# A change to a kernel

A Trainium2 kernel in raw Bass. Each change is traced through the code before it is run; then its result is given, and at the end why.

## The inputs

From the reference program:

~~~python
kernel_name = 'mk_perceiver_d1_seqx_r2_53ed5f'
~~~

The reference program's inputs, by name, type and shape:

~~~text
x: float32 [8, 64, 512]
ctx_1024: float32 [8, 1601, 512]
L0_xattn_Wq: float32 [512, 512]
L0_xattn_bq: float32 [512]
L0_xattn_Wk: float32 [512, 512]
L0_xattn_bk: float32 [512]
L0_xattn_Wv: float32 [512, 512]
L0_xattn_bv: float32 [512]
L0_xattn_Wo: float32 [512, 512]
L0_xattn_bo: float32 [512]
L0_attn_Wl: float32 [512, 512]
L0_attn_Wr: float32 [512, 512]
L0_attn_att_l: float32 [1, 64]
L0_attn_att_r: float32 [1, 64]
L0_attn_Wf: float32 [512, 512]
L0_attn_ln_gamma: float32 [512]
L0_attn_ln_beta: float32 [512]
L0_ffn_router_w: float32 [8, 512]
L0_ffn_router_b: float32 [8]
L0_ffn_w1: float32 [8, 4096, 512]
L0_ffn_b1: float32 [8, 4096]
L0_ffn_w2: float32 [8, 512, 2048]
L0_ffn_b2: float32 [8, 512]
~~~

## The kernel

This version passes the check below. Parts that the changes do not touch are left out, as marked.

~~~python
import concourse.bass as bass
from concourse import mybir
from contextlib import ExitStack
F32 = mybir.dt.float32
I32 = mybir.dt.int32
U32 = mybir.dt.uint32
ALU = mybir.AluOpType
ACT = mybir.ActivationFunctionType
AX = mybir.AxisListType
P = 128
B, S, D = 8, 64, 512
KEYS = 1601
TOK = B * S
T = TOK // P
KD = D // P
JF = KEYS // P
REST = KEYS - JF * P
J = JF + 1
H, HD = 8, 64
E, FF = 8, 2048
M2 = FF // P
W = 64
CH_MAX = 2 * TOK // W + E
PAIRS = B // 2
NC = (KEYS + 511) // 512
NCOLS = [min(512, KEYS - n * 512) for n in range(NC)]
PIECES = 4
SCALE = 1.0 / float(D / 16) ** 0.5
EPS = 1e-5
LOWEST = -3.0e38
class Order:
    def __init__(self, eng, sem, base=0):
        self.eng, self.sem, self.base, self.n = eng, sem, base, 0
    def step(self, ins):
        self.n += 1
        ins.then_inc(self.sem, 1)
        return self.n
    def settle(self, n=None):
        self.eng.wait_ge(self.sem, self.base + (self.n if n is None else n))
    def link(self, ins):
        self.step(ins)
        self.settle()
def perceiver_layer(nc, x, ctx_in, ctxT_in_, wq, bq, wk, bk, wv, bv, wo, bo, wl, wr, att_l, att_r, wf, gamma, beta,
                    rw, rb, w1, b1, w2, b2, out):
    es = ExitStack()
    def sem(name):
        return es.enter_context(nc.semaphore(name))
# ... lines 48 to 54 stand in the diff
        base_i = es.enter_context(nc.sbuf_tensor("base_i", [P, E + 1], I32))
        dest_i = es.enter_context(nc.sbuf_tensor("dest_i", [P, 2, T], I32))
        rows_in = nc.dram_tensor("rows_in", [(CH_MAX + 2) * W, D], F32, kind="Internal").ap()
        rows_out = nc.dram_tensor("rows_out", [(CH_MAX + 2) * W, D], F32, kind="Internal").ap()
        def area(start, *shape):
# ... lines 60 to 66 stand in the diff
            names = "abcd"[:len(shape)]
            return v.rearrange(f"p ({' '.join(names)}) -> p {' '.join(names)}",
                               **dict(zip(names[1:], shape[1:])))
        W1A, W2A, W1B = 0, NW1, NW1 + NW2
        w1buf = [area(W1A, PIECES, 2, KD, 512), area(W1B, PIECES, 2, KD, 512)]
        w2buf = area(W2A, M2, D)
        NT = 2 * KD * KEYS
# ... lines 74 to 141 stand in the diff
        cnt, chs, basef = take(E), take(E), take(E + 1)
        cmp7, cmp9 = take(E, 7), take(E + 1, E)
        endC = at
        at = shared
        b1_s = [take(PIECES, 512) for _ in range(2)]
        cols = take(D)
        b2_s = [cols[0:W, :], take(D)[0:W, :]]
        yrow = cols[W:P, :]
        xg = take(D)[0:W, :]
        xgT = take(KD, W)
        glu = [xn[:, 2, :], take(512)]
# ... lines 153 to 162 stand in the diff
        ctxT_in = [sem(f"ctxT_in{n}") for n in range(NC)]
        ctx_in_s = sem("ctx_in")
# ... lines 165 to 189 stand in the diff
        zero_ok, filled = sem("zero_ok"), sem("filled")
        scattered = sem("scattered")
        w1_in = [[sem(f"w1_in{i}_{n}") for n in range(PIECES)] for i in range(2)]
        w2_in = [sem(f"w2_in{n}") for n in range(2)]
        bias_in = [sem(f"bias_in{i}") for i in range(2)]
# ... lines 195 to 200 left out
        passed = {e.engine: sem(f"passed_{n}") for n, e in (("pe", nc.tensor), ("pool", nc.gpsimd), ("dve", nc.vector))}
        block = es.enter_context(nc.Block())
        def hold(eng, sem_, value):
            eng.wait_ge(sem_, value)
            eng.sem_inc(passed[eng.engine], 1)
        def chunk_range(eng, e):
            lo = eng.value_load(base_i[0:1, bass.ds(e, 1)], min_val=0, max_val=CH_MAX - 1)
            hi = eng.value_load(base_i[0:1, bass.ds(e + 1, 1)], min_val=1, max_val=CH_MAX)
            return lo, hi
# ... lines 210 to 216 stand in the diff
                o_ = n * 2 * KD * 512
                w_ = 2 * KD * NCOLS[n]
                sp.dma_start(ctxT[n].rearrange("p a k c -> p (a k c)"),
                             ctxT_in_[bass.ds(i, 1), :, o_:o_ + w_].rearrange("o p c -> (o p) c")).then_inc(ctxT_in[n], 16)
            def load_rows(i):
                for a_ in range(2):
                    rows = ctx_in[bass.ds(i * 2 + a_, 1), :, :].rearrange("o k d -> (o k) d")
                    sp.dma_start(ctx[a_][:, 0:JF, :],
                                 rows[0:JF * P, :].rearrange("(p j) d -> p j d", j=JF)).then_inc(ctx_in_s, 16)
# ... lines 226 to 234 stand in the diff
                    sp.wait_ge(sc_done, i * NC + (n + 1 - NC))
                    load_turned(i, n)
                sp.wait_ge(av_done, i)
                load_rows(i)
            def load_biases(e, r):
                for a_ in range(2):
                    sp.dma_start(b1_s[r][a_ * W:(a_ + 1) * W, :, :].rearrange("p q c -> p (q c)"),
                                 b1[bass.ds(e, 1), a_, :].rearrange("o c -> (o c)").partition_broadcast(W)).then_inc(bias_in[r], 16)
                sp.dma_start(b2_s[r], b2[bass.ds(e, 1), :].rearrange("o c -> (o c)").partition_broadcast(W)).then_inc(bias_in[r], 16)
# ... lines 244 to 251 left out
                                 w2[bass.ds(e, 1), :, n * (NW2 // 2):(n + 1) * (NW2 // 2)].rearrange("o p c -> (o p) c"))\
                      .then_inc(w2_in[n], 16)
            sp.wait_ge(av_done, PAIRS)
# ... lines 255 to 266 stand in the diff
                    _, hi = chunk_range(sp, ep * 2 + r)
                    sp.wait_ge(down_done, hi)
                    load_down(ep * 2 + (r + 1))
                    sp.wait_ge(yrow_ok, hi)
                    load_biases(ep * 2 + (r + 2), r)
                    load_weights(ep * 2 + (r + 2), r)
            _, hi = chunk_range(sp, E - 2)
            sp.wait_ge(down_done, hi)
# ... lines 275 to 280 left out
        def _(pool):
# ... lines 282 to 301 left out
            o.link(g.affine_select(out=place, in_=place, compare_op=ALU.not_equal, fill=1.0, base=-S,
                                   pattern=[[-1, S]], channel_multiplier=1))
            for i in range(2):
# ... lines 305 to 344 stand in the diff
            for k in range(2):
                for t in range(T):
                    pool.indirect_dma_start(
                        out=rows_in, out_offset=bass.IndirectOffsetOnAxis(ap=dest_i[:, k, t:t + 1].bitcast(U32), axis=0),
                        in_=xn[:, t, :], in_offset=None).then_inc(scattered, 16)
            pool.wait_ge(gate_ok, 1)
            pool.wait_ge(scattered, 16 * 2 * T)
# ... lines 352 to 363 left out
            for t in range(T):
                for k in range(2):
                    pool.indirect_dma_start(
                        out=got[:, k, t, :], out_offset=None, in_=rows_out,
                        in_offset=bass.IndirectOffsetOnAxis(ap=dest_i[:, k, t:t + 1].bitcast(U32), axis=0)).then_inc(got_in[t], 16)
        @block.scalar
        def _(act):
            a = nc.scalar
            for dst, src in ((bq_s, bq), (bk_s, bk), (bv_s, bv)):
                act.dma_start(dst, src).then_inc(small_in, 16)
            act.dma_start(rw_s, rw).then_inc(small_in, 16)
            act.dma_start(bo_s, bo.partition_broadcast(P)).then_inc(wide_in, 16)
# ... lines 376 to 381 stand in the diff
                             ACT.Copy).then_inc(xnT_ok, 1)
            act.wait_ge(small_in, 16 * 7)
            for m in range(KD):
                act.wait_ge(q_done, m + 1)
                a.activation(qT[:, m, :], bank[(0, 1, 6, 7)[m]][:, :], ACT.Identity,
                             bias=bq_s[:, m:m + 1]).then_inc(qT_ok, 1)
            for m in range(KD):
                act.wait_ge(qk_done, m + 1)
# ... lines 390 to 433 stand in the diff
                for u in range(2):
                    act.wait_ge(lin_ok, c * 2 + (u + 1))
                    a.activation(glu[u], glu[u], ACT.Silu).then_inc(silu_ok, 1)
                    act.wait_ge(hidt_done, c * 2 + (u + 1))
                    a.activation(hidT[:, u, :, :], bank[5 + u][:, :].rearrange("p (c n) -> p c n", c=4),
                                 ACT.Copy).then_inc(hidT_ok, 1)
        @block.tensor
        def _(pe):
            mm = nc.tensor.matmul
            def tr(dst, src, n=P):
                return nc.tensor.transpose(dst, src, ident[0:n, 0:n])
            def blocks(dst, lhs, rhs):
                for k in range(KD):
                    ins = mm(dst, lhs(k), rhs(k), start=(k == 0), stop=(k == KD - 1))
                return ins
            pe.wait_ge(const_ok, 1)
            for t in range(T):
                pe.wait_ge(xn_ok, t + 1)
                for k in range(KD):
                    ins = tr(bank[2 + t][:, k * P:(k + 1) * P], xn[:, t, k * P:(k + 1) * P])
# ... lines 454 to 462 left out
                    .then_inc(qk_done, 1)
            for t in range(T):
                ins = blocks(bank[0][:, t:t + 1], lambda k: qT[:, k, t * P:(t + 1) * P], lambda k: bk_s[:, k:k + 1])
# ... lines 466 to 558 stand in the diff
                mm(bank[5][:, t * E:(t + 1) * E], below, both[:, t, :], start=True, stop=(t == 0))
                for u in range(t):
                    mm(bank[5][:, t * E:(t + 1) * E], ones, both[:, u, :], start=False, stop=(u == t - 1))
            for t in range(T):
                ins = mm(bank[5][:, T * E:(T + 1) * E], ones, both[:, t, :], start=(t == 0), stop=(t == T - 1))
            ins.then_inc(rank_done, 1)
            def turn_rows(n):
                hold(pe, xg_in, n)
                for k in range(KD):
                    ins = tr(bank[7][:, k * W:(k + 1) * W], xg[:, k * P:(k + 1) * P], W)
                ins.then_inc(xgt_done, 1)
            def up(r, q):
                for k in range(KD):
                    for a_ in range(2):
                        ins = mm(bank[q][a_ * W:(a_ + 1) * W, :], xgT[:, k, :], w1buf[r][:, q, a_, k, :],
# ... lines 574 to 607 left out
                            down(1, n)
        @block.vector
# ... lines 610 to 711 stand in the diff
            o.link(v.tensor_tensor(lg, bank[4][:, 0:T * E].rearrange("p (t e) -> p t e", t=T), wideT(rb_s), ALU.add))
            def pick(src, best, hot):
# ... lines 714 to 775 left out
def kernel(**inputs):
# ... lines 777 to 785 left out
    b1 = a["L0_ffn_b1"].reshape(E, 2, 2, 2, 512)
# ... lines 787 to 810 left out
    ins, args = {}, []
    for name, arr in arrays.items():
        arr = np.ascontiguousarray(arr)
        ins[f"in_{name}"] = arr
        args.append(nc.dram_tensor(f"in_{name}", arr.shape, mybir.dt.from_np(arr.dtype), kind="ExternalInput").ap())
    args.append(nc.dram_tensor("out", (TOK, D), F32, kind="ExternalOutput").ap())
# ... lines 817 to 819 left out
~~~

## The check

Each version is built for the chip and then run in the instruction-level simulator with its race detector on. The run must end, and the outputs must be finite and agree with the reference within bounds. A version can fail by a data race, a semaphore race, a deadlock, NaN or inf, wrong values, a read of memory that it has not written, or a refusal by the build. The simulator fills memory that was never written with NaN and refuses most reads of bytes that still belong to an earlier tile.

## Change 1, to the kernel above

~~~diff
--- before.py
+++ after.py
@@ -48,7 +48,7 @@
     with es:
         NW1 = M2 * 2 * KD * P
         NW2 = M2 * D
-        NARENA = 53100
+        NARENA = 53184
         arena = es.enter_context(nc.sbuf_tensor("arena", [P, NARENA], F32))
         psum = es.enter_context(nc.psum_tensor("psum", [P, 8 * 512], F32))
         bank = [psum[:, i * 512:(i + 1) * 512] for i in range(8)]
@@ -60,7 +60,7 @@
             n = 1
             for s in shape:
                 n *= s
-            assert start + n <= NARENA
+            assert start + n <= NARENA, start + n
             v = arena[:, start:start + n]
             if len(shape) == 1:
                 return v
@@ -74,68 +74,54 @@
         NCTX = J * D
         ctxT = [area(n * 2 * KD * 512, 2, KD, NCOLS[n]) for n in range(NC)]
         ctx = [area(NT + i * NCTX, J, D) for i in range(2)]
-        at = NT
-        wq_s = area(at, KD, D)
-        wk_s = area(at + KD * D, KD, D)
-        xnT = area(at + 2 * KD * D, KD, TOK)
-        qT = area(at + 3 * KD * D, KD, TOK)
-        NB = KD * D
-        att_tmp = area(W1B, 4, 512)
-        assert NT + 2 * NCTX <= W1B + 2048
-        at = W1B + 2048
-        wv_s, wo_s, wl_s, wr_s, wf_s = (area(at + i * NB, KD, D) for i in range(5))
-        aT = area(at + 5 * NB, KD, TOK)
-        qkT = area(at + 6 * NB, KD, TOK)
-        vT = qkT
-        hT = aT
-        fr = wv_s.rearrange("p k d -> p (k d)").rearrange("p (t d) -> p t d", t=T)
-        hsT = vT
-        xT = hT
-        assert 7 * NB + 2048 <= NW1
-        at = W1B + NW1
+        at = NT + 2 * NCTX
         def take(*shape):
             nonlocal at
-            v = area(at, *shape)
             n = 1
-            for s in shape:
-                n *= s
+            for d_ in shape:
+                n *= d_
             at += n
-            return v
+            return area(at - n, *shape)
+        wv_s, wo_s, wl_s, wr_s, wf_s = (take(KD, D) for _ in range(5))
+        wq_s, wk_s, xnT, qT = wl_s, wr_s, wf_s, wo_s
+        qkT = take(KD, TOK)
+        x2T = qkT
+        pr = take(KEYS)
+        bo_s = pr[:, 0:D]
+        ao = take(D)
+        place = take(S)
+        same = take(P)
+        zeros = take(P)
+        assert at <= W1B + NW1, at
+        at = W1B + NW1
         xres = take(T, D)
         xn = take(T, D)
-        h_nat = xn
         ident = take(P)
-        ones = take(P)
-        same = take(P)
-        below = take(P)
-        place = take(S)
-        bq_s, bk_s, bv_s = take(KD), take(KD), take(KD)
-        iota = take(E)
-        over = take(7)
-        tri = take(E + 1, E)
-        rb_s = take(E)
-        rw_s = take(KD, E)
-        attl_s, attr_s = take(HD), take(HD)
-        stats, mv, rstd = take(T, 6), take(T, 2), take(T)
-        half = take(1)
         gate = take(2, T)
         shared = at
-        pr = take(KEYS)
-        prT = take(J, P)
+        gamma_s, beta_s = take(D), take(D)
         qp = take(KD, P)
-        ao = take(D)
+        v_nat, vT, h_nat, hT, fr, att_p = take(D), take(KD, P), take(D), take(KD, P), take(D), take(D)
+        wide = [take(D) for _ in range(2)]
+        yn, hsT = v_nat, vT
+        aT = hT
+        ones = take(P)
+        below = take(P)
+        bq_s, bk_s, bv_s = take(KD), take(KD), take(KD)
+        iota, over, tri = take(E), take(7), take(E + 1, E)
+        rb_s, rw_s = take(E), take(KD, E)
+        attl_s, attr_s = take(HD), take(HD)
+        stats, mv, rstd, half = take(T, 6), take(T, 2), take(T), take(1)
         bkq = take(T)
         bkq1, mx, mxr, nb, den, rec = (take(1) for _ in range(6))
-        bo_s = take(D)
-        zeros = take(D)
+        sl, sr, slm, srx = take(H), take(H), take(H), take(2)
+        lg = take(T, E)
+        over_prT = at
+        prT = take(J, P)
         endB = at
-        at = shared
-        lk = [take(D) for _ in range(2)]
-        spread = [take(2, H, S) for _ in range(1)][0]
-        gamma_s, beta_s = take(D), take(D)
-        sl, sr, slm, srx = take(T, H), take(T, H), take(T, H), take(2)
-        mxl = take(P)
-        lg, eq, cand, oh1, oh2, lg2, both, rank = (take(T, E) for _ in range(8))
+        at = over_prT
+        mxl = wide[0][:, 0:P]
+        eq, cand, oh1, oh2, lg2, both, rank = (take(T, E) for _ in range(7))
         top = take(2, T)
         idx, ew, wsum = take(T), take(T), take(T)
         dst_f = take(2, T)
@@ -153,10 +139,9 @@
         hid = [xn[:, 3, :], take(512)]
         hidT = xn[:, 0:2, :].rearrange("p u (c n) -> p u c n", c=4)
         endD = at
-        print("SBUF floats", endB, endC, endD)
         assert max(endB, endC, endD) <= NARENA, (endB, endC, endD)
         got = area(W1A, 2, T, D)
-        x_in = sem("x_in")
+        x_in = [sem(f"x_in{t}") for t in range(T)]
         wqk_in = sem("wqk_in")
         small_in = sem("small_in")
         wide_in = sem("wide_in")
@@ -165,25 +150,25 @@
         wc_in = sem("wc_in")
         const_ok = sem("const_ok")
         p_order, v_order, a_order = sem("p_order"), sem("v_order"), sem("a_order")
-        rstd_ok = sem("rstd_ok")
-        var_ok = sem("var_ok")
-        xn_ok = sem("xn_ok")
-        xb_ok = sem("xb_ok")
+        var_ok = [sem(f"var{n}_ok") for n in range(4)]
+        rstd_ok = [sem(f"rstd{n}_ok") for n in range(4)]
+        xn_ok, xb_ok = sem("xn_ok"), sem("xb_ok")
         xt_done, xnT_ok = sem("xt_done"), sem("xnT_ok")
         q_done, qT_ok = sem("q_done"), sem("qT_ok")
         qk_done, qkT_ok = sem("qk_done"), sem("qkT_ok")
         bkq_done, bkq_ok = sem("bkq_done"), sem("bkq_ok")
         qp_ok, sc_done, row_order, nb_ok, exp_ok = sem("qp_ok"), sem("sc_done"), sem("row_order"), sem("nb_ok"), sem("exp_ok")
-        prt_done, prt_act, prt_dve = sem("prt_done"), sem("prt_act"), sem("prt_dve")
+        prt_done, prT_ok = sem("prt_done"), sem("prT_ok")
         av_done, rec_ok, ao_ok, at_done, aT_ok = sem("av_done"), sem("rec_ok"), sem("ao_ok"), sem("at_done"), sem("aT_ok")
-        v_done, vT_ok = sem("v_done"), sem("vT_ok")
+        v_done, v_ok, vt_done, vT_ok = sem("v_done"), sem("v_ok"), sem("vt_done"), sem("vT_ok")
         o_done, x1_ok = sem("o_done"), sem("x1_ok")
         h_ok, ht_done, hT_ok = sem("h_ok"), sem("ht_done"), sem("hT_ok")
-        f_done, fr_ok = sem("f_done"), sem("fr_ok")
-        srs_ok, srT_done, mxl_ok, srm_done = sem("srs_ok"), sem("srT_done"), sem("mxl_ok"), sem("srm_done")
+        fl_done, fr_done, fr_ok = sem("fl_done"), sem("fr_done"), sem("fr_ok")
+        side_order, sr_ok, srT_done, mxl_ok, srm_done = sem("side_order"), sem("sr_ok"), sem("srT_done"), sem("mxl_ok"), sem("srm_done")
         spread_ok, st_done, arg_ok, pexp_ok = sem("spread_ok"), sem("st_done"), sem("arg_ok"), sem("pexp_ok")
         pden_done, pn_ok, hs_done, hsT_ok = sem("pden_done"), sem("pn_ok"), sem("hs_done"), sem("hsT_ok")
-        wf_done, yn_ok, x2_ok = sem("wf_done"), sem("yn_ok"), sem("x2_ok")
+        wf_done, yn_ok, g_order, x2_ok = sem("wf_done"), sem("yn_ok"), sem("g_order"), sem("x2_ok")
+        n_order = sem("n_order")
         xn2_ok, x2t_done, xT_ok = sem("xn2_ok"), sem("x2t_done"), sem("xT_ok")
         lg_done, top_ok, ew_ok, hot_ok, rank_done = sem("lg_done"), sem("top_ok"), sem("ew_ok"), sem("hot_ok"), sem("rank_done")
         base_ok, dest_ok, gate_ok = sem("base_ok"), sem("dest_ok"), sem("gate_ok")
@@ -210,7 +195,7 @@
         @block.sync
         def _(sp):
             for t in range(T):
-                sp.dma_start(xres[:, t, :], x[t * P:(t + 1) * P, :]).then_inc(x_in, 16)
+                sp.dma_start(xres[:, t, :], x[t * P:(t + 1) * P, :]).then_inc(x_in[t], 16)
             sp.dma_start(wq_s, wq).then_inc(wqk_in, 16)
             sp.dma_start(wk_s, wk).then_inc(wqk_in, 16)
             def load_turned(i, n):
@@ -226,9 +211,10 @@
                     sp.dma_start(ctx[a_][0:REST, JF, :], rows[JF * P:KEYS, :]).then_inc(ctx_in_s, 16)
             for n in range(NC):
                 load_turned(0, n)
+            load_rows(0)
+            sp.dma_start(wv_s, wv).then_inc(wc_in, 16)
             sp.wait_ge(bkq_done, 1)
-            load_rows(0)
-            for src, dst in ((wv, wv_s), (wo, wo_s), (wl, wl_s), (wr, wr_s), (wf, wf_s)):
+            for src, dst in ((wo, wo_s), (wl, wl_s), (wr, wr_s), (wf, wf_s)):
                 sp.dma_start(dst, src).then_inc(wc_in, 16)
             with sp.Fori(1, PAIRS) as i:
                 for n in range(NC):
@@ -255,12 +241,7 @@
             load_weights(0, 0)
             load_down(0)
             sp.wait_ge(lg_done, T)
-            sp.wait_ge(pn_ok, T)
             load_weights(1, 1)
-            sp.wait_ge(gate_ok, 1)
-            sp.wait_ge(scattered, 16 * 2 * T)
-            load_biases(0, 0)
-            load_biases(1, 1)
             sp.wait_ge(base_ok, 1)
             with sp.Fori(0, E // 2 - 1) as ep:
                 for r in range(2):
@@ -305,40 +286,47 @@
                 o.link(g.memset(same[i * S:(i + 1) * S, i * S:(i + 1) * S], 1.0))
             for e in range(1, E + 1):
                 o.link(g.memset(tri[:, e, 0:e], 1.0))
-            o.settle()
             g.memset(zeros, 0.0).then_inc(const_ok, 1)
-            pool.wait_ge(const_ok, 1)
-            for n in range((CH_MAX + 2) * W // P):
-                pool.dma_start(rows_in[n * P:(n + 1) * P, :], zeros).then_inc(filled, 16)
-                pool.dma_start(rows_out[n * P:(n + 1) * P, :], zeros).then_inc(filled, 16)
-            def layer_rstd(n):
-                pool.wait_ge(var_ok, n + 1)
-                g.tensor_tensor(rstd[:, n % T:n % T + 1], mv[:, n % T, 1:2], half, ALU.pow).then_inc(rstd_ok, 1)
+            def layer_rstd(kind, n, col):
+                pool.wait_ge(var_ok[kind], n + 1)
+                g.tensor_tensor(rstd[:, col:col + 1], mv[:, col, 1:2], half, ALU.pow).then_inc(rstd_ok[kind], 1)
             for n in range(T):
-                layer_rstd(n)
+                layer_rstd(0, n, n)
             pool.wait_ge(wide_in, 16)
             for t in range(T):
                 pool.wait_ge(xn_ok, t + 1)
                 g.tensor_tensor(xres[:, t, :], xres[:, t, :], bo_s, ALU.add).then_inc(xb_ok, 1)
             def queries(i):
                 g.tensor_copy(qp, qkT[:, :, bass.ds(i * P, P)]).then_inc(qp_ok, 1)
+            def tile_rows(ap, t):
+                return ap[:, bass.ds(t, 1), :].rearrange("p o d -> p (o d)")
+            def tile_c(t, more):
+                layer_rstd(1, t, 1)
+                if more:
+                    pool.wait_ge(sc_done, t * NC + 2 * NC)
+                    queries(t + 2)
+                layer_rstd(2, t, 2)
+                og = Order(pool, g_order, t * 2)
+                pool.wait_ge(yn_ok, t + 1)
+                og.link(g.tensor_tensor(yn, yn, gamma_s, ALU.mult))
+                og.link(g.tensor_tensor(yn, yn, beta_s, ALU.add))
+                rows = tile_rows(xres, t)
+                g.tensor_tensor(rows, rows, yn, ALU.add).then_inc(x2_ok, 1)
+                layer_rstd(3, t, 3)
             pool.wait_ge(qkT_ok, KD)
             queries(0)
-            with pool.Fori(1, PAIRS) as i:
-                pool.wait_ge(sc_done, i * NC)
-                queries(i)
-            for n in range(T, 3 * T):
-                layer_rstd(n)
-            for t in range(T):
-                pool.wait_ge(yn_ok, t + 1)
-                if t == 0:
-                    pool.wait_ge(wide_in, 48)
-                buf = xn[:, t, :]
-                o.link(g.tensor_tensor(buf, buf, gamma_s, ALU.mult))
-                o.link(g.tensor_tensor(buf, buf, beta_s, ALU.add))
-                g.tensor_tensor(xres[:, t, :], xres[:, t, :], buf, ALU.add).then_inc(x2_ok, 1)
-            for n in range(3 * T, 4 * T):
-                layer_rstd(n)
+            pool.wait_ge(sc_done, NC)
+            queries(1)
+            pool.wait_ge(wide_in, 48)
+            with pool.Fori(0, PAIRS - 2) as t:
+                tile_c(t, True)
+            tile_c(PAIRS - 2, False)
+            pool.wait_ge(const_ok, 1)
+            wide_zeros = zeros.unsqueeze(1).to_broadcast([P, KD, P])
+            for n in range((CH_MAX + 2) * W // P):
+                for table in (rows_in, rows_out):
+                    pool.dma_start(table[n * P:(n + 1) * P, :].rearrange("p (k c) -> p k c", k=KD), wide_zeros).then_inc(filled, 16)
+            tile_c(PAIRS - 1, False)
             pool.wait_ge(filled, 32 * ((CH_MAX + 2) * W // P))
             pool.wait_ge(dest_ok, 1)
             pool.wait_ge(xn2_ok, T)
@@ -376,6 +364,8 @@
             act.dma_start(rb_s, rb.partition_broadcast(P)).then_inc(small_in, 16)
             act.dma_start(attl_s, att_l.partition_broadcast(P)).then_inc(small_in, 16)
             act.dma_start(attr_s, att_r.partition_broadcast(P)).then_inc(small_in, 16)
+            act.dma_start(gamma_s, gamma.partition_broadcast(P)).then_inc(wide_in, 16)
+            act.dma_start(beta_s, beta.partition_broadcast(P)).then_inc(wide_in, 16)
             for t in range(T):
                 act.wait_ge(xt_done, t + 1)
                 a.activation(xnT[:, :, t * P:(t + 1) * P], bank[2 + t][:, :].rearrange("p (k c) -> p k c", k=KD),
@@ -390,44 +380,62 @@
                 a.activation(qkT[:, m, :], bank[2 + m][:, :], ACT.Copy).then_inc(qkT_ok, 1)
             act.wait_ge(bkq_done, 1)
             a.activation(bkq, bank[0][:, 0:T], ACT.Copy).then_inc(bkq_ok, 1)
-            with act.Fori(0, PAIRS) as i:
+            def wide_exp(i):
                 act.wait_ge(nb_ok, i + 1)
                 a.activation(pr, psum[:, 0:KEYS], ACT.Exp, bias=nb, scale=SCALE, accum_out=den).then_inc(exp_ok, 1)
-                for n in (0, 2):
+            def turned_exps(i):
+                for n in range(NC):
                     act.wait_ge(prt_done, i * NC + (n + 1))
-                    a.activation(prT[:, 4 * n:4 * n + 4, :], bank[4][:, :].rearrange("p (j c) -> p j c", j=4),
-                                 ACT.Copy).then_inc(prt_act, 1)
-                act.wait_ge(at_done, i + 1)
-                a.activation(aT[:, :, bass.ds(i * P, P)], bank[7][:, :].rearrange("p (k c) -> p k c", k=KD),
-                             ACT.Copy).then_inc(aT_ok, 1)
-            act.wait_ge(aT_ok, PAIRS)
-            act.dma_start(gamma_s, gamma.partition_broadcast(P)).then_inc(wide_in, 16)
-            act.dma_start(beta_s, beta.partition_broadcast(P)).then_inc(wide_in, 16)
-            for m in range(KD):
-                act.wait_ge(v_done, m + 1)
-                a.activation(vT[:, m, :], bank[m][:, :], ACT.Identity, bias=bv_s[:, m:m + 1]).then_inc(vT_ok, 1)
-            for t in range(T):
-                act.wait_ge(ht_done, t + 1)
-                a.activation(hT[:, :, t * P:(t + 1) * P], bank[t][:, :].rearrange("p (k c) -> p k c", k=KD),
-                             ACT.Copy).then_inc(hT_ok, 1)
-            for t in range(T):
-                act.wait_ge(f_done, 2 * t + 2)
-                a.activation(fr[:, t, :], bank[t][:, :], ACT.Copy).then_inc(fr_ok, 1)
-            for t in range(T):
+                    if n < NC - 1:
+                        ins = a.activation(prT[:, 4 * n:4 * n + 4, :], bank[n].rearrange("p (j c) -> p j c", j=4), ACT.Copy)
+                    else:
+                        ins = a.activation(prT[0:REST, JF, :], bank[n][0:REST, 0:P], ACT.Copy)
+                    ins.then_inc(prT_ok, 1)
+            def turned(dst, src, done, n, ok):
+                act.wait_ge(done, n)
+                a.activation(dst, src.rearrange("p (k c) -> p k c", k=KD), ACT.Copy).then_inc(ok, 1)
+            def values(t):
+                act.wait_ge(v_done, t + 1)
+                a.activation(v_nat, bank[5], ACT.Copy).then_inc(v_ok, 1)
+                act.wait_ge(vt_done, t + 1)
+                for k in range(KD):
+                    ins = a.activation(vT[:, k, :], bank[6][:, k * P:(k + 1) * P], ACT.Identity, bias=bv_s[:, k:k + 1])
+                ins.then_inc(vT_ok, 1)
+                turned(hT, bank[5], ht_done, t + 1, hT_ok)
+            def right_side(t):
+                act.wait_ge(fr_done, t + 1)
+                a.activation(fr, bank[7], ACT.Copy).then_inc(fr_ok, 1)
+            def heads(t):
                 act.wait_ge(arg_ok, t + 1)
-                a.activation(att_tmp[:, t, :], att_tmp[:, t, :], ACT.Exp).then_inc(pexp_ok, 1)
-            for t in range(T):
-                for b2_ in range(2):
-                    act.wait_ge(hs_done, 2 * t + b2_ + 1)
-                    a.activation(hsT[:, :, t * P + b2_ * S:t * P + (b2_ + 1) * S],
-                                 bank[4 + 2 * (t % 2) + b2_][:, 0:KD * S].rearrange("p (k c) -> p k c", k=KD),
-                                 ACT.Copy).then_inc(hsT_ok, 1)
-            for t in range(T):
-                act.wait_ge(x2t_done, t + 1)
-                a.activation(xT[:, :, t * P:(t + 1) * P], bank[t][:, :].rearrange("p (k c) -> p k c", k=KD),
-                             ACT.Copy).then_inc(xT_ok, 1)
+                a.activation(att_p, att_p, ACT.Exp).then_inc(pexp_ok, 1)
+                act.wait_ge(hs_done, t + 1)
+                for b_ in range(2):
+                    ins = a.activation(hsT[:, :, b_ * S:(b_ + 1) * S], bank[6 + b_][:, 0:KD * S].rearrange("p (k c) -> p k c", k=KD), ACT.Copy)
+                ins.then_inc(hsT_ok, 1)
+            wide_exp(0)
+            turned_exps(0)
+            turned(aT, bank[0], at_done, 1, aT_ok)
+            with act.Fori(1, PAIRS) as i:
+                values(i - 1)
+                wide_exp(i)
+                right_side(i - 1)
+                turned_exps(i)
+                heads(i - 1)
+                turned(aT, bank[0], at_done, i + 1, aT_ok)
+            values(PAIRS - 1)
+            right_side(PAIRS - 1)
+            heads(PAIRS - 1)
+            for t in range(T):
+                turned(x2T[:, :, t * P:(t + 1) * P], bank[(0, 1, 2, 3)[t]], x2t_done, t + 1, xT_ok)
             act.wait_ge(top_ok, 1)
             a.activation(ew, ew, ACT.Exp).then_inc(ew_ok, 1)
+            act.wait_ge(gate_ok, 1)
+            act.wait_ge(scattered, 16 * 2 * T)
+            for e in range(2):
+                for a_ in range(2):
+                    act.dma_start(b1_s[e][a_ * W:(a_ + 1) * W, :, :].rearrange("p q c -> p (q c)"),
+                                  b1[e, a_, :].partition_broadcast(W)).then_inc(bias_in[e], 16)
+                act.dma_start(b2_s[e], b2[e, :].partition_broadcast(W)).then_inc(bias_in[e], 16)
             act.wait_ge(base_ok, 1)
             total = act.value_load(base_i[0:1, E:E + 1], min_val=1, max_val=CH_MAX)
             with act.Fori(0, total) as c:
@@ -466,93 +474,109 @@
             ins.then_inc(bkq_done, 1)
             pe.wait_ge(qkT_ok, KD)
             pe.wait_ge(bkq_ok, 1)
-            with pe.Fori(0, PAIRS) as i:
-                hold(pe, qp_ok, i + 1)
-                for n in range(NC):
-                    hold(pe, ctxT_in[n], i * 16 + 16)
-                    for k in range(KD):
-                        for a_ in range(2):
-                            ins = mm(psum[a_ * S:(a_ + 1) * S, n * 512:n * 512 + NCOLS[n]], qp[:, k, a_ * S:(a_ + 1) * S],
-                                     ctxT[n][:, a_, k, :], start=(k == 0), stop=(k == KD - 1))
-                    ins.then_inc(sc_done, 1)
+            def scores(i, n):
+                hold(pe, ctxT_in[n], i * 16 + 16)
+                for k in range(KD):
+                    for a_ in range(2):
+                        ins = mm(psum[a_ * S:(a_ + 1) * S, n * 512:n * 512 + NCOLS[n]], qp[:, k, a_ * S:(a_ + 1) * S],
+                                 ctxT[n][:, a_, k, :], start=(k == 0), stop=(k == KD - 1))
+                ins.then_inc(sc_done, 1)
+            def turn_exps(i):
                 hold(pe, exp_ok, i + 1)
                 for n in range(NC):
-                    if n >= 2:
-                        hold(pe, (prt_act, prt_dve)[n % 2], i * 2 + 1)
                     for j in range(4 * n, min(4 * n + 4, J)):
                         w_ = REST if j == JF else P
-                        ins = tr(bank[4 + n % 2][0:w_, (j % 4) * P:(j % 4 + 1) * P], pr[:, j * P:j * P + w_])
+                        ins = tr(bank[n][0:w_, (j % 4) * P:(j % 4 + 1) * P], pr[:, j * P:j * P + w_])
                     ins.then_inc(prt_done, 1)
-                hold(pe, ctx_in_s, i * 64 + 64)
-                for j in range(J):
+            def weigh(i, js):
+                for j in js:
+                    if j == 0:
+                        hold(pe, ctx_in_s, i * 64 + 64)
                     if j % 4 == 0:
-                        n = j // 4
-                        hold(pe, (prt_act, prt_dve)[n % 2], i * 2 + (n // 2 + 1))
+                        hold(pe, prT_ok, i * NC + (j // 4 + 1))
                     w_ = REST if j == JF else P
                     for a_ in range(2):
-                        ins = mm(bank[6][a_ * S:(a_ + 1) * S, :], prT[0:w_, j, a_ * S:(a_ + 1) * S], ctx[a_][0:w_, j, :],
+                        ins = mm(bank[4][a_ * S:(a_ + 1) * S, :], prT[0:w_, j, a_ * S:(a_ + 1) * S], ctx[a_][0:w_, j, :],
                                  start=(j == 0), stop=(j == J - 1))
-                ins.then_inc(av_done, 1)
-                hold(pe, ao_ok, i + 1)
+                    if j == J - 1:
+                        ins.then_inc(av_done, 1)
+            def turn(dst, src, ok, n, done):
+                hold(pe, ok, n)
                 for k in range(KD):
-                    ins = tr(bank[7][:, k * P:(k + 1) * P], ao[:, k * P:(k + 1) * P])
-                ins.then_inc(at_done, 1)
-            pe.wait_ge(aT_ok, PAIRS)
+                    ins = tr(dst[:, k * P:(k + 1) * P], src[:, k * P:(k + 1) * P])
+                ins.then_inc(done, 1)
+            def project(dst, lhsT, w_, ok, n, done):
+                hold(pe, ok, n)
+                blocks(dst, lambda k: lhsT[:, k, :], lambda k: w_[:, k, :]).then_inc(done, 1)
+            def step_bc(i, b, c):
+                t = i - 1
+                if b:
+                    hold(pe, qp_ok, i + 1)
+                    scores(i, 0)
+                if c:
+                    project(bank[5], aT, wv_s, aT_ok, t + 1, v_done)
+                if b:
+                    scores(i, 1)
+                if c:
+                    turn(bank[6], v_nat, v_ok, t + 1, vt_done)
+                if b:
+                    scores(i, 2)
+                if c:
+                    project(bank[7], vT, wo_s, vT_ok, t + 1, o_done)
+                if b:
+                    scores(i, 3)
+                if c:
+                    turn(bank[5], h_nat, h_ok, t + 1, ht_done)
+                    project(bank[6], hT, wl_s, hT_ok, t + 1, fl_done)
+                    blocks(bank[7], lambda k: hT[:, k, :], lambda k: wr_s[:, k, :]).then_inc(fr_done, 1)
+                if b:
+                    turn_exps(i)
+                if c:
+                    hold(pe, sr_ok, t + 1)
+                    tr(bank[5][0:H, 0:P], sr).then_inc(srT_done, 1)
+                if b:
+                    weigh(i, range(0, 2))
+                if c:
+                    hold(pe, mxl_ok, t + 1)
+                    mm(bank[5][:, 256:256 + H], mxl[0:H, :], ident[0:H, 0:H], start=True, stop=True).then_inc(srm_done, 1)
+                if b:
+                    weigh(i, range(2, 5))
+                if c:
+                    hold(pe, spread_ok, t + 1)
+                    for n in range(2):
+                        ins = mm(bank[6 + n], same, wide[n], start=True, stop=True)
+                    ins.then_inc(st_done, 1)
+                if b:
+                    weigh(i, range(5, 8))
+                if c:
+                    hold(pe, pexp_ok, t + 1)
+                    mm(bank[5], same, att_p, start=True, stop=True).then_inc(pden_done, 1)
+                if b:
+                    weigh(i, range(8, 10))
+                if c:
+                    hold(pe, pn_ok, t + 1)
+                    for h in range(H):
+                        for b_ in range(2):
+                            q = (h % 2) * HD
+                            ins = mm(bank[6 + b_][q:q + HD, (h // 2) * S:(h // 2 + 1) * S],
+                                     fr[b_ * S:(b_ + 1) * S, h * HD:(h + 1) * HD],
+                                     att_p[b_ * S:(b_ + 1) * S, h * S:(h + 1) * S], start=True, stop=True)
+                    ins.then_inc(hs_done, 1)
+                if b:
+                    weigh(i, range(10, J))
+                if c:
+                    project(bank[5], hsT, wf_s, hsT_ok, t + 1, wf_done)
+                if b:
+                    turn(bank[0], ao, ao_ok, i + 1, at_done)
+            step_bc(0, True, False)
             pe.wait_ge(wc_in, 16 * 5)
-            for m in range(KD):
-                blocks(bank[m][:, :], lambda k: wv_s[:, k, m * P:(m + 1) * P], lambda k: aT[:, k, :]).then_inc(v_done, 1)
-            pe.wait_ge(vT_ok, KD)
-            for t in range(T):
-                blocks(bank[4 + t][:, :], lambda k: vT[:, k, t * P:(t + 1) * P], lambda k: wo_s[:, k, :]).then_inc(o_done, 1)
-            for t in range(T):
-                pe.wait_ge(h_ok, t + 1)
-                for k in range(KD):
-                    ins = tr(bank[t][:, k * P:(k + 1) * P], h_nat[:, t, k * P:(k + 1) * P])
-                ins.then_inc(ht_done, 1)
-            for t in range(T):
-                pe.wait_ge(hT_ok, t + 1)
-                blocks(bank[4 + t][:, :], lambda k: hT[:, k, t * P:(t + 1) * P], lambda k: wl_s[:, k, :]).then_inc(f_done, 1)
-                blocks(bank[t][:, :], lambda k: hT[:, k, t * P:(t + 1) * P], lambda k: wr_s[:, k, :]).then_inc(f_done, 1)
-            for t in range(T):
-                pe.wait_ge(srs_ok, t + 1)
-                tr(bank[4 + t][0:H, 0:P], sr[:, t, :]).then_inc(srT_done, 1)
-                pe.wait_ge(mxl_ok, t + 1)
-                mm(bank[4 + t][:, 256:256 + H], mxl[0:H, :], ident[0:H, 0:H], start=True, stop=True).then_inc(srm_done, 1)
-            def self_scores(t):
-                pe.wait_ge(spread_ok, t + 1)
-                if t == 0:
-                    pe.wait_ge(fr_ok, T)
-                mm(bank[0][:, :], same, spread[:, 0, :, :].rearrange("p h n -> p (h n)"), start=True, stop=True)
-                mm(bank[1][:, :], same, spread[:, 1, :, :].rearrange("p h n -> p (h n)"), start=True, stop=True).then_inc(st_done, 1)
-            def self_weigh(t):
-                pe.wait_ge(pexp_ok, t + 1)
-                mm(bank[2 + t % 2][:, :], same, att_tmp[:, t, :], start=True, stop=True).then_inc(pden_done, 1)
-                pe.wait_ge(pn_ok, t + 1)
-                if t >= 2:
-                    pe.wait_ge(hsT_ok, 2 * (t - 1))
-                for b_ in range(2):
-                    for h in range(H):
-                        q = (h % 2) * HD
-                        ins = mm(bank[4 + 2 * (t % 2) + b_][q:q + HD, (h // 2) * S:(h // 2 + 1) * S],
-                                 fr[b_ * S:(b_ + 1) * S, t, h * HD:(h + 1) * HD],
-                                 att_tmp[b_ * S:(b_ + 1) * S, t, h * S:(h + 1) * S], start=True, stop=True)
-                    ins.then_inc(hs_done, 1)
-            self_scores(0)
-            for t in range(T):
-                if t + 1 < T:
-                    self_scores(t + 1)
-                self_weigh(t)
-            for t in range(T):
-                pe.wait_ge(hsT_ok, 2 * t + 2)
-                blocks(bank[t][:, :], lambda k: hsT[:, k, t * P:(t + 1) * P], lambda k: wf_s[:, k, :]).then_inc(wf_done, 1)
-            for t in range(T):
-                pe.wait_ge(xn2_ok, t + 1)
-                for k in range(KD):
-                    ins = tr(bank[t][:, k * P:(k + 1) * P], xn[:, t, k * P:(k + 1) * P])
-                ins.then_inc(x2t_done, 1)
-            for t in range(T):
+            with pe.Fori(1, PAIRS) as i:
+                step_bc(i, True, True)
+            step_bc(PAIRS, False, True)
+            for t in range(T):
+                turn(bank[t], xn[:, t, :], xn2_ok, t + 1, x2t_done)
                 pe.wait_ge(xT_ok, t + 1)
-                blocks(bank[4][:, t * E:(t + 1) * E], lambda k: xT[:, k, t * P:(t + 1) * P], lambda k: rw_s[:, k, :])\
+                blocks(bank[4][:, t * E:(t + 1) * E], lambda k: x2T[:, k, t * P:(t + 1) * P], lambda k: rw_s[:, k, :])\
                     .then_inc(lg_done, 1)
             pe.wait_ge(hot_ok, 1)
             for t in range(T):
@@ -610,102 +634,119 @@
         def _(dve):
             v = nc.vector
             o = Order(dve, v_order)
-            def norm_stats(n, src):
-                t = n % T
-                o.link(v.bn_stats(stats[:, t, :], src))
-                o.link(v.bn_aggr(mv[:, t, :], stats[:, t, :]))
-                v.tensor_scalar(mv[:, t, 1:2], mv[:, t, 1:2], EPS, None, ALU.add).then_inc(var_ok, 1)
-            def normalise(n, dst, src):
-                t = n % T
-                dve.wait_ge(rstd_ok, n + 1)
-                return v.tensor_scalar(dst, src, mv[:, t, 0:1], rstd[:, t:t + 1], ALU.subtract, ALU.mult)
-            for t in range(T):
-                if t == 0:
-                    dve.wait_ge(x_in, 16 * T)
-                norm_stats(t, xres[:, t, :])
-            for t in range(T):
-                normalise(t, xn[:, t, :], xres[:, t, :]).then_inc(xn_ok, 1)
-            dve.wait_ge(bkq_ok, 1)
-            with dve.Fori(0, PAIRS) as i:
+            def norm_stats(kind, col, src, oc):
+                oc.link(v.bn_stats(stats[:, col, :], src))
+                oc.link(v.bn_aggr(mv[:, col, :], stats[:, col, :]))
+                v.tensor_scalar(mv[:, col, 1:2], mv[:, col, 1:2], EPS, None, ALU.add).then_inc(var_ok[kind], 1)
+            def normalise(kind, n, col, dst, src):
+                dve.wait_ge(rstd_ok[kind], n + 1)
+                return v.tensor_scalar(dst, src, mv[:, col, 0:1], rstd[:, col:col + 1], ALU.subtract, ALU.mult)
+            for t in range(T):
+                dve.wait_ge(x_in[t], 16)
+                norm_stats(0, t, xres[:, t, :], o)
+                if t:
+                    normalise(0, t - 1, t - 1, xn[:, t - 1, :], xres[:, t - 1, :]).then_inc(xn_ok, 1)
+            normalise(0, T - 1, T - 1, xn[:, T - 1, :], xres[:, T - 1, :]).then_inc(xn_ok, 1)
+            def tile_rows(ap, t):
+                return ap[:, bass.ds(t, 1), :].rearrange("p o d -> p (o d)")
+            def row_max(i):
                 ob = Order(dve, row_order, i * 3)
                 ob.link(v.tensor_copy(bkq1, bkq[:, bass.ds(i, 1)]))
-                dve.wait_ge(sc_done, i * NC + NC)
+                hold(dve, sc_done, i * NC + NC)
                 ob.link(v.tensor_reduce(mx, psum[:, 0:KEYS], AX.X, ALU.max))
                 ob.link(v.tensor_tensor(mxr, mx, bkq1, ALU.add))
                 v.tensor_scalar(nb, bkq1, mxr, SCALE, ALU.subtract, ALU.mult).then_inc(nb_ok, 1)
+            def row_recip(i):
                 dve.wait_ge(exp_ok, i + 1)
                 v.reciprocal(rec, den).then_inc(rec_ok, 1)
-                for n in (1, 3):
-                    dve.wait_ge(prt_done, i * NC + (n + 1))
-                    if n == 1:
-                        v.tensor_copy(prT[:, 4:8, :], bank[5][:, :].rearrange("p (j c) -> p j c", j=4)).then_inc(prt_dve, 1)
-                    else:
-                        v.tensor_copy(prT[0:REST, JF, :], bank[5][0:REST, 0:P]).then_inc(prt_dve, 1)
-                dve.wait_ge(av_done, i + 1)
-                dve.wait_ge(rec_ok, i + 1)
-                v.tensor_scalar(ao, bank[6][:, :], rec, None, ALU.mult).then_inc(ao_ok, 1)
-            for t in range(T):
-                dve.wait_ge(o_done, t + 1)
-                dve.wait_ge(xb_ok, t + 1)
-                o.link(v.tensor_tensor(xres[:, t, :], bank[4 + t][:, :], xres[:, t, :], ALU.add))
-                norm_stats(T + t, xres[:, t, :])
-                normalise(T + t, xn[:, t, :], xres[:, t, :]).then_inc(h_ok, 1)
-            for t in range(T):
-                for side, (att, dst) in enumerate(((attl_s, sl), (attr_s, sr))):
-                    tmp = lk[side]
-                    if side:
-                        dve.wait_ge(fr_ok, t + 1)
-                        o.link(v.scalar_tensor_tensor(out=tmp, in0=fr[:, t, :], scalar=0.01, in1=fr[:, t, :],
-                                                      op0=ALU.mult, op1=ALU.max))
-                    else:
-                        dve.wait_ge(f_done, 2 * t + 1)
-                        o.link(v.tensor_scalar(tmp, bank[4 + t][:, :], 0.01, None, ALU.mult))
-                        o.link(v.tensor_tensor(tmp, bank[4 + t][:, :], tmp, ALU.max))
-                    th = tmp.rearrange("p (h d) -> p h d", h=H)
-                    o.link(v.tensor_tensor(th, th, att.unsqueeze(1).to_broadcast([P, H, HD]), ALU.mult))
-                    ins = v.tensor_reduce(dst[:, t, :], th, AX.X, ALU.add)
-                    if side:
-                        ins.then_inc(srs_ok, 1)
-                    else:
-                        o.step(ins)
-            o.settle()
-            for t in range(T):
+            def attended(i):
+                hold(dve, av_done, i + 1)
+                hold(dve, rec_ok, i + 1)
+                v.tensor_scalar(ao, bank[4], rec, None, ALU.mult).then_inc(ao_ok, 1)
+            def add_cross(t):
+                on = Order(dve, n_order, t * 9)
+                hold(dve, o_done, t + 1)
+                rows = tile_rows(xres, t)
+                on.link(v.tensor_tensor(rows, bank[7], rows, ALU.add))
+                norm_stats(1, 1, rows, on)
+                normalise(1, t, 1, h_nat, rows).then_inc(h_ok, 1)
+            def side(t, n):
+                os_ = Order(dve, side_order, t * 10 + 4 * n)
+                tmp = wide[n]
+                if n:
+                    dve.wait_ge(fr_ok, t + 1)
+                    os_.link(v.scalar_tensor_tensor(out=tmp, in0=fr, scalar=0.01, in1=fr, op0=ALU.mult, op1=ALU.max))
+                else:
+                    dve.wait_ge(fl_done, t + 1)
+                    os_.link(v.tensor_scalar(tmp, bank[6], 0.01, None, ALU.mult))
+                    os_.link(v.tensor_tensor(tmp, bank[6], tmp, ALU.max))
+                th = tmp.rearrange("p (h d) -> p h d", h=H)
+                att = (attl_s, attr_s)[n]
+                os_.link(v.tensor_tensor(th, th, att.unsqueeze(1).to_broadcast([P, H, HD]), ALU.mult))
+                ins = v.tensor_reduce((sl, sr)[n], th, AX.X, ALU.add)
+                if n:
+                    ins.then_inc(sr_ok, 1)
+                else:
+                    os_.link(ins)
+            def spread_left(t):
+                os_ = Order(dve, side_order, t * 10 + 6)
                 dve.wait_ge(srT_done, t + 1)
-                o.link(v.tensor_reduce(srx[0:H, :], bank[4 + t][0:H, 0:P].rearrange("h (b m) -> h b m", b=2), AX.X, ALU.max))
+                os_.link(v.tensor_reduce(srx[0:H, :], bank[5][0:H, 0:P].rearrange("h (b m) -> h b m", b=2), AX.X, ALU.max))
                 v.tensor_copy(mxl[0:H, :].rearrange("h (b m) -> h b m", b=2),
                               srx[0:H, :].unsqueeze(2).to_broadcast([H, 2, S])).then_inc(mxl_ok, 1)
                 dve.wait_ge(srm_done, t + 1)
-                o.link(v.tensor_tensor(slm[:, t, :], sl[:, t, :], bank[4 + t][:, 256:256 + H], ALU.add))
-            def spread_left(t):
-                if t:
-                    dve.wait_ge(st_done, t)
-                wide = place.unsqueeze(1).to_broadcast([P, H, S])
-                o.link(v.tensor_tensor(spread[:, 0, :, :], sl[:, t, :].unsqueeze(2).to_broadcast([P, H, S]), wide, ALU.mult))
-                v.tensor_tensor(spread[:, 1, :, :], slm[:, t, :].unsqueeze(2).to_broadcast([P, H, S]), wide, ALU.mult)\
+                os_.link(v.tensor_tensor(slm, sl, bank[5][:, 256:256 + H], ALU.add))
+                mask = place.unsqueeze(1).to_broadcast([P, H, S])
+                os_.link(v.tensor_tensor(wide[0].rearrange("p (h n) -> p h n", h=H), sl.unsqueeze(2).to_broadcast([P, H, S]), mask, ALU.mult))
+                v.tensor_tensor(wide[1].rearrange("p (h n) -> p h n", h=H), slm.unsqueeze(2).to_broadcast([P, H, S]), mask, ALU.mult)\
                     .then_inc(spread_ok, 1)
-            spread_left(0)
-            for t in range(T):
+            def exponents(t):
+                os_ = Order(dve, side_order, t * 10 + 9)
                 dve.wait_ge(st_done, t + 1)
-                dst = att_tmp[:, t, :]
-                o.link(v.tensor_tensor(dst.rearrange("p (h n) -> p h n", h=H),
-                                       bank[0][:, :].rearrange("p (h n) -> p h n", h=H),
-                                       sr[:, t, :].unsqueeze(2).to_broadcast([P, H, S]), ALU.add))
-                v.tensor_tensor(dst, dst, bank[1][:, :], ALU.subtract).then_inc(arg_ok, 1)
-                if t + 1 < T:
-                    dve.wait_ge(arg_ok, t + 1)
-                    spread_left(t + 1)
+                os_.link(v.tensor_tensor(att_p.rearrange("p (h n) -> p h n", h=H), bank[6].rearrange("p (h n) -> p h n", h=H),
+                                         sr.unsqueeze(2).to_broadcast([P, H, S]), ALU.add))
+                v.tensor_tensor(att_p, att_p, bank[7], ALU.subtract).then_inc(arg_ok, 1)
+            def shares(t):
+                on = Order(dve, n_order, t * 9 + 3)
                 dve.wait_ge(pden_done, t + 1)
-                o.link(v.reciprocal(lk[t % 2], bank[2 + t % 2][:, :]))
-                v.tensor_tensor(dst, dst, lk[t % 2], ALU.mult).then_inc(pn_ok, 1)
-            for t in range(T):
+                on.link(v.reciprocal(wide[0], bank[5]))
+                v.tensor_tensor(att_p, att_p, wide[0], ALU.mult).then_inc(pn_ok, 1)
+            def add_self(t):
+                on = Order(dve, n_order, t * 9 + 4)
                 dve.wait_ge(wf_done, t + 1)
-                o.link(v.tensor_tensor(xn[:, t, :], bank[t][:, :], xn[:, t, :], ALU.add))
-                norm_stats(2 * T + t, xn[:, t, :])
-                normalise(2 * T + t, xn[:, t, :], xn[:, t, :]).then_inc(yn_ok, 1)
-            for t in range(T):
-                dve.wait_ge(x2_ok, t + 1)
-                norm_stats(3 * T + t, xres[:, t, :])
-                normalise(3 * T + t, xn[:, t, :], xres[:, t, :]).then_inc(xn2_ok, 1)
+                on.link(v.tensor_tensor(yn, bank[5], h_nat, ALU.add))
+                norm_stats(2, 2, yn, on)
+                normalise(2, t, 2, yn, yn).then_inc(yn_ok, 1)
+                hold(dve, x2_ok, t + 1)
+                rows = tile_rows(xres, t)
+                norm_stats(3, 3, rows, on)
+                normalise(3, t, 3, tile_rows(xn, t), rows).then_inc(xn2_ok, 1)
+            dve.wait_ge(bkq_ok, 1)
+            dve.wait_ge(small_in, 16 * 7)
+            row_max(0)
+            row_recip(0)
+            attended(0)
+            dve.wait_ge(xb_ok, T)
+            with dve.Fori(1, PAIRS) as i:
+                t = i - 1
+                add_cross(t)
+                row_max(i)
+                side(t, 0)
+                row_recip(i)
+                side(t, 1)
+                spread_left(t)
+                exponents(t)
+                shares(t)
+                attended(i)
+                add_self(t)
+            t = PAIRS - 1
+            add_cross(t)
+            side(t, 0)
+            side(t, 1)
+            spread_left(t)
+            exponents(t)
+            shares(t)
+            add_self(t)
             dve.wait_ge(lg_done, T)
             wideE = lambda ap: ap.unsqueeze(2).to_broadcast([P, T, E])
             wideT = lambda ap: ap.unsqueeze(1).to_broadcast([P, T, E])
~~~

### Trace

1. Hunks in order.
 - NARENA 53100→53184; assert text.
 - Arena layout rebuilt: `wq_s, wk_s, xnT, qT` alias `wl_s, wr_s, wf_s, wo_s`; `bo_s = pr[:, 0:D]`; `zeros` becomes [P, 128] and `ao`, `place`, `same`, `zeros` move below W1B+NW1; per-tile `v_nat, vT, h_nat, hT, fr, att_p, wide`.
 - Semaphores: `x_in[t]`, `var_ok[kind]`, `rstd_ok[kind]`, `prT_ok`, `side_order`, `n_order`, `g_order`.
 - SP: rows and `wv` loaded early; waits on `pn_ok`, `gate_ok`, `scattered` and the first bias loads removed.
 - Pool: `tile_c`; fill DMAs issued late, from broadcast `zeros`.
 - ACT: gamma and beta DMAs moved to the start; loop rebuilt; first bias loads added.
 - PE and DVE: loops rebuilt as `step_bc` and per-tile functions.

2. Space. NT = 12808, NCTX = 6656, so `at` starts at 26120. Five weights give 36360, `qkT` 38408, `pr` 40009, `ao` 40521, `place` 40585, `same` 40713, `zeros` 40841. The bound is 24576+16384 = 40960, so the assert holds. Upper part: `xres`, `xn` to 45056, `ident` 45184, `gate` 45192 (= shared), gamma/beta 46216, `qp` 46728, six 512s 49800, `wide` 50824, `ones`/`below` 51080, biases 51092, iota/over/tri 51179, rb/rw 51219, att 51347, stats to half 51384, bkq 51388, six scalars 51394, sl to srx 51420, `lg` 51452, `prT` 53116. This is under 53184. In bytes, 53184*4 = 212736, plus 36 for `base_i` and 32 for `dest_i` = 212804, against about 208 KiB. It just fits.

3. Early aliases. Does loading `wo, wl, wr, wf` overwrite live `qT, wq, wk, xnT`? Those loads follow `sp.wait_ge(bkq_done, 1)`, carried by the last matmul that reads `qT`. The Trainium skill's TensorE page says matmuls complete in program order, so the q and qk products are finished too. `wv_s` has its own bytes. Closed by that wait.

4. Order counters. `n_order` per tile: add_cross 1+2 = 3, shares 1 (base 3), add_self 1+2+2 = 5 (base 4), total 9, matching `t * 9`. `side_order`: side 0 has 3 links and a linked reduce = 4; side 1 has 2, giving 6; spread_left 3, giving 9; exponents 1, giving 10. This matches `t * 10`. `g_order` is 2 per tile, `row_order` 3. All bases agree.

5. Progress. PE i=1 holds `qp_ok` ≥ 2, from `queries(1)` after `sc_done` 4. For i=2 `qp_ok` ≥ 3 comes from `tile_c(0, True)`, which waits `var_ok[1]` ≥ 1 (DVE `add_cross(0)`, after `o_done` 1 in PE's trip 1) and `sc_done` ≥ 8 (also trip 1). For i=3, `tile_c(1, True)` waits `sc_done` ≥ 12, given in trip 2. `tile_c(2, False)` and `tile_c(3, False)` need no scores. No cycle appears.

6. Fresh waits on split semaphores. `dve.wait_ge(x_in[t], 16)` names one DMA per semaphore, so 16 means that tile. `wc_in` is only awaited at 80, its full total. `small_in` has seven DMAs (bq, bk, bv, rw, rb, attl, attr) and is awaited at 112. All three are full-count waits.

7. `wide_in` is next. ACT now issues `act.dma_start(bo_s, ...).then_inc(wide_in, 16)`, then the rb and att loads, then `act.dma_start(gamma_s, ...).then_inc(wide_in, 16)` and the same for `beta_s`. Printed lines hold no wait between them. Pool runs `pool.wait_ge(wide_in, 16)` and then reads `bo_s`. Can 16 be reached before bo has landed? In the old text gamma and beta followed `act.wait_ge(aT_ok, PAIRS)`, which depends on Pool's `queries`, issued after that wait, so only bo could reach 16. The `aT_ok` wait is gone from in front of them.

8. Numbers for that case. Three DMAs can supply up to 48. The DMA page of the Trainium skill says engines finish independently, that on an ACT-issued DMA unused engines' increments are posted at once, and that two DMAs in flight on one semaphore can satisfy a wait before the first has landed; completion is not FIFO per issuing engine. With 12 increments from bo and 4 from gamma, the wait on 16 passes while part of `bo_s` is unwritten. Being issued first on the same queue does not close it. Nor does Pool's preceding `rstd_ok` work: it depends on the x loads, not on bo. The later `pool.wait_ge(wide_in, 48)` is a full count but comes after the reads of `bo_s`. This is a wait that different increments can meet, and a possible stale read behind it.

9. `bo_s` under `pr`: does ACT's first Exp overwrite it while it is being read? Exp(0) needs `nb_ok`, `sc_done` and `qp_ok` 1, whose Pool copy follows the four adds; each Q7 core starts the copy only after its own share of the adds, and completion needs all eight. Ordered.

10. Removed SP waits. `load_weights(1, 1)` now waits only for `lg_done` T. w1buf[1] spans 24576..40960, including `zeros` at 40713..40841, in piece 3. The 26 fill DMAs read `zeros`; Pool only issues them before `tile_c(PAIRS - 1)`, and `pool.wait_ge(filled, ...)` comes after it. `lg_done` depends on `x2_ok` and `rstd_ok[3]`, both before the `filled` wait. The body of `load_weights` is left out; unless it holds a wait, its piece 3 write is unordered with the fill reads. This is a second hazard, a write over DMA sources, met much later.

11. Moved bias loads. ACT waits `gate_ok` 1 and `scattered` 128, then writes `b1_s`, `b2_s` with three DMAs per `bias_in[e]`. They end at 50312 and do not touch `ones`/`below` at 50824. No fault follows there.

12. Weighing. The layout, counters and slot order hold. Two unordered places remain: the `wide_in` wait at 16 with three DMAs outstanding, near the start, and the `zeros` overwrite near the router. The first exists on every run as an ambiguous wait and is met first. The forecast is that the race detector will refuse `pool.wait_ge(wide_in, 16)` as a semaphore race.

Verdict before the run: it fails with a semaphore race (chance of passing: 7 in 100).

### Result

The version failed with a semaphore race.

~~~text
SemaphoreRace: Pool (I-427) waits for semaphore $106 wide_in >= 16, which can be met by Activation (I-646) (incremented it to 16) and also by Activation (I-651) (incremented it to 48): on hardware the wait may pass after either.
~~~

## Trying a fix

Steps 7 and 8 found this: I-646 at 16 and I-651 at 48 are ACT's `wide_in` loads, likely `bo_s` and `beta_s`. Pool must await all 48 before reading `bo_s`. Step 10's `zeros` overwrite needs `filled`; reuse of `bank[0]`, `bank[5]` and `v_nat` across tiles needs two holds.

~~~diff
--- before.py
+++ after.py
@@ -242,4 +242,5 @@
             load_down(0)
             sp.wait_ge(lg_done, T)
+            sp.wait_ge(filled, 32 * ((CH_MAX + 2) * W // P))
             load_weights(1, 1)
             sp.wait_ge(base_ok, 1)
@@ -293,5 +294,5 @@
             for n in range(T):
                 layer_rstd(0, n, n)
-            pool.wait_ge(wide_in, 16)
+            pool.wait_ge(wide_in, 48)
             for t in range(T):
                 pool.wait_ge(xn_ok, t + 1)
@@ -569,4 +570,7 @@
                 if b:
                     turn(bank[0], ao, ao_ok, i + 1, at_done)
+                    hold(pe, aT_ok, i + 1)
+                if c:
+                    hold(pe, x2_ok, t + 1)
             step_bc(0, True, False)
             pe.wait_ge(wc_in, 16 * 5)
~~~

The count 48 needs all three loads. `filled` at 416 ends the 26 reads of `zeros`. Holding `aT_ok` keeps the next scores off `bank[0]` until ACT has copied it; holding `x2_ok` protects `bank[5]` and `yn`, which shares `v_nat`. Neither producer needs a later PE step, so no cycle should arise, and no space is added. Left-out lines and the large rebuild may still hide another fault, so a pass is likely but not sure. Chance of passing: 70 in 100.

The patched version passed the check.

The run confirms that the patched version passes; it was not run on a chip and no run tested the `filled`, `aT_ok` or `x2_ok` hunk alone. "Pool must await all 48" is too strong: a semaphore of its own for gamma and beta would do. The `filled` hunk guesses at `load_weights`. The patch cures the fault but over-orders: the adds of `bo_s` wait for two other loads, and the next `scores` for Pool's add.

## Why change 1 failed

The rule that decides is the one in the message: a wait must not be met by an increment that it does not count, unless that increment is ordered after the wait or after the increments that the wait counts. Those of gamma and beta are ordered after neither. The DMA page of the Trainium skill gives the hardware side, as step 8 recounts, so a chip could add a partly loaded `bo_s` (not run).

In the passing kernel `act.wait_ge(aT_ok, PAIRS)` stood before the gamma and beta loads. It depends on Pool's `queries`, issued after the wait on 16.

The trace in hindsight. Steps 7 and 8 decided it. Step 12 is false in "Two unordered places remain"; the code shows at least three more, none of them run as a failure. `scores(i, 0)` of the next trip writes bank 0 without waiting for ACT's `aT` copy from it. `project(bank[5], aT, ...)` does not wait for the DVE read of `bank[5]` in `add_self`. ACT's next write of `v_nat` does not wait for Pool's last read of `yn`, which is the same memory. The patched version holds `aT_ok` for the first and `x2_ok` for the other two. Step 10's second fault rests on the left-out body of `load_weights`; the patched version waits for `filled` and so does not have it. The failing result settles the `wide_in` doubt only.

To carry over. When a DMA load that shares a semaphore with another is moved, or a wait in front of it is removed, recount the increments that can arrive at each wait. Each one that the wait does not count must be ordered after the wait or after the increments that it counts.
